# Loading of convolution inputs and kernel strips on the SP queue, regrouped by kernel-generation group

A Trainium2 kernel in raw Bass, reviewed for correctness before it was run.

## The reference

~~~python
import numpy as np
import jax
import jax.numpy as jnp
def _softmax(x, axis=-1):
    return jax.nn.softmax(x, axis=axis)
def _gelu(x):
    return jax.nn.gelu(x, approximate=True)
def _silu(x):
    return jax.nn.silu(x)
def _sigmoid(x):
    return jax.nn.sigmoid(x)
def _layernorm(x, axis=-1, eps=1e-05):
    m = jnp.mean(x, axis=axis, keepdims=True)
    v = jnp.var(x, axis=axis, keepdims=True)
    return (x - m) / jnp.sqrt(v + eps)
def _scatter_add(tgt, idx, src, axis=0):
    return tgt.at[idx].add(src)
def _segment_sum(src, seg, n):
    return jax.ops.segment_sum(src, seg, n)
kernel_name = 'mk_cond_resid_d2_seqx_r8_51c48e'
def setup_inputs(seed: int=0):
    np.random.seed(seed)
    _w = jnp.asarray
    def _rec_inputs():
        import jax
        import jax.numpy as jnp
        _rk = jax.random.key(seed)
        x = -0.0003929 + 0.9999 * jax.random.normal(jax.random.fold_in(_rk, 1), (128, 32, 512), jnp.float32)
        _lenS = 32 - jax.random.randint(jax.random.fold_in(_rk, 7), (128,), 0, max(1, 32 // 4) + 1, jnp.int32)
        _lenS2 = 32 - jax.random.randint(jax.random.fold_in(_rk, 8), (128,), 0, max(1, 32 // 4) + 1, jnp.int32)
        itok_B_78_3631 = jax.random.randint(jax.random.fold_in(_rk, 11), (128,), 78, 454, jnp.int32)
        itok_B_6_15 = jax.random.randint(jax.random.fold_in(_rk, 12), (128,), 6, 16, jnp.int32)
        return (x, itok_B_78_3631, itok_B_6_15)
    x, itok_B_78_3631, itok_B_6_15 = _rec_inputs()
    def _L0_cond_setup():
        import math
        import jax, jax.numpy as jnp
        import numpy as np
        B, H, N, L = (16, 32, 64, 512)
        DT_MIN, DT_MAX = (0.001, 0.1)
        def _get_kernel(log_dt, C, log_A_real, A_imag, length):
            dt = jnp.exp(log_dt)
            Cc = C[..., 0] + 1j * C[..., 1]
            A = -jnp.exp(log_A_real) + 1j * A_imag
            dtA = A * dt[:, None]
            Ct = Cc * (jnp.exp(dtA) - 1.0) / A
            P = dtA[:, :, None] * jnp.arange(length, dtype=jnp.float32)
            K = 2.0 * jnp.einsum('hn,hnl->hl', Ct, jnp.exp(P)).real
            return K
        key = jax.random.key(seed)
        ks = jax.random.split(key, 5)
        u = jax.random.normal(ks[0], (B, H, L), dtype=jnp.float32)
        log_dt = jax.random.uniform(ks[1], (H,), dtype=jnp.float32) * (math.log(DT_MAX) - math.log(DT_MIN)) + math.log(DT_MIN)
        C = jax.random.normal(ks[2], (H, N, 2), dtype=jnp.float32)
        log_A_real = jnp.log(0.5 * jnp.ones((H, N), dtype=jnp.float32))
        A_imag = math.pi * jnp.broadcast_to(jnp.arange(N, dtype=jnp.float32), (H, N))
        D = jax.random.normal(ks[3], (H,), dtype=jnp.float32)
        length = jax.random.randint(ks[4], (B,), 1, L + 1, dtype=jnp.int32)
        return {'u': u, 'log_dt': log_dt, 'C': C, 'log_A_real': log_A_real, 'A_imag': A_imag, 'D': D, 'length': length}
    _L0_cond_all = _L0_cond_setup()
    _L0_cond_in = {k: v for k, v in _L0_cond_all.items() if k in ('log_dt', 'C', 'log_A_real', 'A_imag', 'D')}
    del _L0_cond_all
    def _L1_cond_setup():
        import jax, jax.numpy as jnp
        import numpy as np
        B, S, D_IN, D_OUT = (4, 256, 512, 512)
        RANK, MAX_LORAS = (16, 32)
        key = jax.random.key(seed)
        ks = jax.random.split(key, 6)
        x = jax.random.normal(ks[0], (B, S, D_IN), dtype=jnp.float32)
        adapter_ids = jax.random.randint(ks[1], (B,), 0, MAX_LORAS)
        base_weight = jax.random.normal(ks[2], (D_OUT, D_IN), dtype=jnp.float32) * D_IN ** (-0.5)
        base_bias = jax.random.normal(ks[3], (D_OUT,), dtype=jnp.float32) * 0.01
        lora_A_w = jax.random.normal(ks[4], (MAX_LORAS, RANK, D_IN), dtype=jnp.float32) * D_IN ** (-0.5)
        lora_B_w = jax.random.normal(ks[5], (MAX_LORAS, D_OUT, RANK), dtype=jnp.float32) * RANK ** (-0.5)
        return {'x': x, 'adapter_ids': adapter_ids, 'base_weight': base_weight, 'base_bias': base_bias, 'lora_A_w': lora_A_w, 'lora_B_w': lora_B_w}
    _L1_cond_all = _L1_cond_setup()
    _L1_cond_in = {k: v for k, v in _L1_cond_all.items() if k in ('base_weight', 'base_bias', 'lora_A_w', 'lora_B_w')}
    del _L1_cond_all
    return {'x': x, 'itok_B_78_3631': itok_B_78_3631, 'itok_B_6_15': itok_B_6_15, 'L0_cond_log_dt': _L0_cond_in['log_dt'], 'L0_cond_C': _L0_cond_in['C'], 'L0_cond_log_A_real': _L0_cond_in['log_A_real'], 'L0_cond_A_imag': _L0_cond_in['A_imag'], 'L0_cond_D': _L0_cond_in['D'], 'L1_cond_base_weight': _L1_cond_in['base_weight'], 'L1_cond_base_bias': _L1_cond_in['base_bias'], 'L1_cond_lora_A_w': _L1_cond_in['lora_A_w'], 'L1_cond_lora_B_w': _L1_cond_in['lora_B_w']}
def reference(x, itok_B_78_3631, itok_B_6_15, L0_cond_log_dt, L0_cond_C, L0_cond_log_A_real, L0_cond_A_imag, L0_cond_D, L1_cond_base_weight, L1_cond_base_bias, L1_cond_lora_A_w, L1_cond_lora_B_w):
    import jax
    import jax.numpy as jnp
    def _L0_cond_ref(u, log_dt, C, log_A_real, A_imag, D, length):
        import math
        import jax, jax.numpy as jnp
        import numpy as np
        B, H, N, L = (16, 32, 64, 512)
        DT_MIN, DT_MAX = (0.001, 0.1)
        def _get_kernel(log_dt, C, log_A_real, A_imag, length):
            dt = jnp.exp(log_dt)
            Cc = C[..., 0] + 1j * C[..., 1]
            A = -jnp.exp(log_A_real) + 1j * A_imag
            dtA = A * dt[:, None]
            Ct = Cc * (jnp.exp(dtA) - 1.0) / A
            P = dtA[:, :, None] * jnp.arange(length, dtype=jnp.float32)
            K = 2.0 * jnp.einsum('hn,hnl->hl', Ct, jnp.exp(P)).real
            return K
        Bq, Hq, Lq = u.shape
        K = _get_kernel(log_dt, C, log_A_real, A_imag, Lq)
        n = 2 * Lq
        kf = jnp.fft.rfft(K, n=n)
        uf = jnp.fft.rfft(u, n=n)
        y = jnp.fft.irfft(uf * kf[None], n=n)[..., :Lq]
        y = y + u * D[:, None]
        mask = (jnp.arange(Lq)[None, :] < length[:, None]).astype(u.dtype)
        return y * mask[:, None, :]
    def _L1_cond_ref(x, adapter_ids, base_weight, base_bias, lora_A_w, lora_B_w):
        import jax, jax.numpy as jnp
        import numpy as np
        B, S, D_IN, D_OUT = (4, 256, 512, 512)
        RANK, MAX_LORAS = (16, 32)
        result = jnp.einsum('bsd,od->bso', x, base_weight) + base_bias
        A = lora_A_w[adapter_ids]
        Bw = lora_B_w[adapter_ids]
        h = jnp.einsum('bsd,brd->bsr', x, A)
        lora_out = jnp.einsum('bsr,bor->bso', h, Bw)
        result = result + lora_out
        return result.astype(x.dtype)
    x = x + _L0_cond_ref(x, L0_cond_log_dt, L0_cond_C, L0_cond_log_A_real, L0_cond_A_imag, L0_cond_D, itok_B_78_3631)
    x = x + _L1_cond_ref(x, itok_B_6_15, L1_cond_base_weight, L1_cond_base_bias, L1_cond_lora_A_w, L1_cond_lora_B_w)
    return x
_drawn_inputs = setup_inputs
def setup_inputs(seed=0):
    import zlib
    import numpy as np
    out = dict(_drawn_inputs(seed))
    spreads = {'L0_cond_log_A_real': (-0.6931471824645996, 0.2)}
    factors = {'L1_cond_base_bias': 8.0}
    for name, (base, spread) in spreads.items():
        noise = np.random.default_rng([zlib.crc32(name.encode()), seed]).standard_normal(out[name].shape)
        drawn = base * np.exp(spread * noise) if base else spread * noise
        out[name] = jnp.asarray(drawn.astype(out[name].dtype))
    for name, factor in factors.items():
        out[name] = (out[name] * factor).astype(out[name].dtype)
    return out
~~~

## The kernel before

This version failed with a semaphore race:

~~~text
SemaphoreRace: SP (I-2709) waits for semaphore $126 k_stored >= 24, which can be met part-way through Activation (I-1323) (incremented it to 32): on hardware the wait may pass before all of it has landed.
~~~

~~~python
import math
from contextlib import ExitStack
import concourse.bass as bass
from concourse import mybir
F32 = mybir.dt.float32
F32R = mybir.dt.float32r
I32 = mybir.dt.int32
ALU = mybir.AluOpType
ACT = mybir.ActivationFunctionType
P = 128
NB, NH, L = 128, 32, 512
NS = 64
LC = L // P
AD, R = 32, 16
NA, NC = 16, 32
BT = P // NH
NT = NB // BT
BR = BT * R
PAD = P + L
assert NA * NC == L and 2 * NS == P
TWO_PI_HI = 6.28125
TWO_PI_LO = 2 * math.pi - TWO_PI_HI
PI = 3.1415925
ROUND = 1.5 * 2.0 ** 23
G = 8
NG = NH // G
NF = 2 * NA + NC
LOG2_E = 1 / math.log(2)
LN2_HI = 0.693359375
LN2_LO = math.log(2) - LN2_HI
XS = 4
CS = 2
ZS = 4
KS = 2
TS = 2
BS = XS
OS = XS
assert TS == CS
def build(nc, x_conv, x_tile, params, table, d_row, length, ids_row, w_t, bias, a_t, b_rows, out):
    ctx = ExitStack()
    with ctx:
        def sb(name, shape, dt=F32):
            return ctx.enter_context(nc.sbuf_tensor(name, shape, dt))
        def pb(name, shape):
            return ctx.enter_context(nc.psum_tensor(name, shape, F32))
        def sem(name):
            return ctx.enter_context(nc.semaphore(name))
        k_pad = nc.dram_tensor("k_pad", (NH, PAD), F32, kind="Internal").ap()
        par = sb("par", [P, 5, NH])
        tab = sb("tab", [P, 3, NF])
        dt = sb("dt", [P, NH])
        ea = sb("ea", [P, NH])
        zr = sb("zr", [P, NH])
        zi = sb("zi", [P, NH])
        ez = sb("ez", [P, NH])
        ex = sb("ex", [P, 4, NH])
        ex_i = sb("ex_i", [P, NH], I32)
        an = sb("an", [P, 2, 2, NH])
        cs = sb("cs", [P, 2, NH])
        sm = sb("sm", [P, 10, NH])
        mag = sb("mag", [P, NH, NA + NC])
        ang = sb("ang", [P, G, NF])
        trn = sb("trn", [P, G, NF])
        red = sb("red", [P, G, NF])
        sines = sb("sines", [P, G, NF])
        gg = sb("gg", [P, KS, G, NA])
        g2 = sb("g2", [P, G, NA])
        ee = sb("ee", [P, KS, G, NC])
        k_sb = sb("k_sb", [NA, KS, G * NC])
        d_sb = sb("d_sb", [1, NH * NC])
        row0 = sb("row0", [1, NA])
        zero = sb("zero", [NH, P])
        pos = sb("pos", [P, LC, NB], I32)
        len_sb = sb("len_sb", [P, NB], I32)
        mask = sb("mask", [P, LC, NB])
        x_in = sb("x_in", [P, XS, L])
        strip = sb("strip", [P, XS, L])
        xc_hi = sb("xc_hi", [P, CS, L], F32R)
        xc_lo = sb("xc_lo", [P, CS, L], F32R)
        s_hi = sb("s_hi", [P, CS, L], F32R)
        s_lo = sb("s_lo", [P, CS, L], F32R)
        z_all = sb("z_all", [P, LC, NB, NH])
        w_sb = sb("w_sb", [P, LC, L])
        w_hi = sb("w_hi", [P, LC, L], F32R)
        w_lo = sb("w_lo", [P, LC, L], F32R)
        eye = sb("eye", [P, P])
        a_raw = sb("a_raw", [P, AD, LC * R])
        a_hl = sb("a_hl", [P, AD, 2, LC * R], F32R)
        ids = sb("ids", [1, NB], I32)
        id_f = sb("id_f", [1, 2, NB])
        ag = sb("ag", [P, TS, LC, 2, BT, R], F32R)
        own = sb("own", [BR, BT, NH])
        bias_sb = sb("bias_sb", [P, L])
        x_t = sb("x_t", [P, TS, L])
        x_hi = xc_hi[:, :, :].rearrange("p s (c n) -> p s c n", c=LC)
        x_lo = xc_lo[:, :, :].rearrange("p s (c n) -> p s c n", c=LC)
        b_raw = x_in[0:BR, :, :]
        o_sb = strip
        b_hl = sb("b_hl", [P, TS, L], F32R)
        h_b = sb("h_b", [BR, TS, P])
        h_s = sb("h_s", [BR, TS, P])
        h_m = sb("h_m", [BR, TS, P])
        h_hi = sb("h_hi", [P, TS, P], F32R)
        h_lo = sb("h_lo", [BR, TS, P], F32R)
        k_ps = pb("k_ps", [P, KS, L])
        z_ps = pb("z_ps", [P, ZS, L])
        y_ps = pb("y_ps", [P, TS, L])
        h_ps = z_ps
        par_in, table_in, d_in, len_in, ids_in = (sem(n) for n in ("par_in", "table_in", "d_in", "len_in", "ids_in"))
        w_in, a_in, bias_in = sem("w_in"), sem("a_in"), sem("bias_in")
        x_landed = [sem(f"x_landed{s}") for s in range(XS)]
        strip_landed = [sem(f"strip_landed{s}") for s in range(XS)]
        xt_landed = [sem(f"xt_landed{s}") for s in range(TS)]
        b_landed = [sem(f"b_landed{s}") for s in range(BS)]
        stored = [sem(f"stored{s}") for s in range(OS)]
        k_stored, pad_stored = sem("k_stored"), sem("pad_stored")
        pool_step, dve_step = sem("pool_step"), sem("dve_step")
        pos_ready, zeroed, ea_ready, zr_ready, ez_ready = (
            sem(n) for n in ("pos_ready", "zeroed", "ea_ready", "zr_ready", "ez_ready"))
        den_ready, exponents, mags, angle_ready, cs_ready, ct_ready = (
            sem(n) for n in ("den_ready", "exponents", "mags", "angle_ready", "cs_ready", "ct_ready"))
        reduced, sines_ready, factors, k_done, k_copied = (
            sem(n) for n in ("reduced", "sines_ready", "factors", "k_done", "k_copied"))
        conv_done, z_masked = sem("conv_done"), sem("z_masked")
        x1_done = sem("x1_done")
        xc_hi_done, xc_lo_done, s_hi_done, s_lo_done = (
            sem(n) for n in ("xc_hi_done", "xc_lo_done", "s_hi_done", "s_lo_done"))
        w_eye, w_hi_done, w_split = sem("w_eye"), sem("w_hi_done"), sem("w_split")
        a_hi_done, a_split, ids_ready, own_ready = sem("a_hi_done"), sem("a_split"), sem("ids_ready"), sem("own_ready")
        gathered = sem("gathered")
        xhi_done, xlo_done, bhi_done, blo_done = sem("xhi_done"), sem("xlo_done"), sem("bhi_done"), sem("blo_done")
        h_done, hb_done, hs_done, hm_done, hhi_done, hlo_done = (
            sem(n) for n in ("h_done", "hb_done", "hs_done", "hm_done", "hhi_done", "hlo_done"))
        base_done, y_done, o_done = sem("base_done"), sem("y_done"), sem("o_done")
        block = ctx.enter_context(nc.Block())
        @block.sync
        def _(sp):
            sp.dma_start(par[:, :, :], params).then_inc(par_in, 16)
            sp.dma_start(tab[:, :, :], table).then_inc(table_in, 16)
            sp.dma_start(d_sb[:, :], d_row).then_inc(d_in, 16)
            sp.dma_start(ids[:, :], ids_row).then_inc(ids_in, 16)
            sp.wait_ge(zeroed, 1)
            sp.dma_start(k_pad[:, 0:P], zero[:, :]).then_inc(pad_stored, 16)
            sp.dma_start(len_sb[:, :], length.to_broadcast((P, NB))).then_inc(len_in, 16)
            def load_x(h, s):
                sp.dma_start(x_in[:, s, :], x_conv[h]).then_inc(x_landed[s], 16)
            def load_strip(h, s):
                row = k_pad[bass.ds(h, 1), 1:1 + L]
                src = bass.AP(tensor=row.tensor, offset=row.offset, ap=[[1, P], [1, L]])
                sp.dma_start(strip[:, s, :], src).then_inc(strip_landed[s], 16)
            for s in range(XS):
                load_x(s, s)
            sp.dma_start(a_raw[:, :, :], a_t).then_inc(a_in, 16)
            sp.dma_start(w_sb[:, :, :], w_t).then_inc(w_in, 16)
            sp.dma_start(bias_sb[:, :], bias.to_broadcast((P, L))).then_inc(bias_in, 16)
            sp.wait_ge(pad_stored, 16)
            sp.wait_ge(k_stored, 16)
            for s in range(XS):
                load_strip(s, s)
            with sp.Fori(1, NH // XS) as lap:
                sp.wait_ge(k_stored, lap * 8 + 16)
                for s in range(XS):
                    h = lap * XS + s
                    sp.wait_ge(xc_lo_done, h + (1 - XS))
                    load_x(h, s)
                    sp.wait_ge(s_lo_done, h + (1 - XS))
                    load_strip(h, s)
            sp.wait_ge(ids_ready, 1)
            def load_b(t, s):
                for q in range(BT):
                    i = sp.value_load(ids[0:1, bass.ds(t * BT + q, 1)], min_val=0, max_val=AD - 1)
                    sp.dma_start(b_raw[R * q:R * (q + 1), s, :],
                                 b_rows[bass.ds(i * R, R), :]).then_inc(b_landed[s], 16)
            def load_x_tile(t, s):
                sp.dma_start(x_t[:, s, :], x_tile[t]).then_inc(xt_landed[s], 16)
            def store(t, s):
                sp.wait_ge(o_done, t + 1)
                sp.dma_start(out[bass.ds(t * P, P), :], o_sb[:, s, :]).then_inc(stored[s], 16)
            for t in range(TS):
                load_x_tile(t, t)
            sp.wait_ge(xc_lo_done, NH)
            for t in range(BS):
                load_b(t, t)
            for t in range(TS, BS):
                sp.wait_ge(xlo_done, t + (1 - TS))
                load_x_tile(t, t % TS)
            with sp.Fori(1, NT // BS) as lap:
                for s in range(BS):
                    t = lap * BS + s
                    sp.wait_ge(bhi_done, t + (1 - BS))
                    sp.wait_ge(blo_done, t + (1 - BS))
                    load_b(t, s)
                    sp.wait_ge(xlo_done, t + (1 - TS))
                    load_x_tile(t, s % TS)
                    store(t - BS, s)
            for s in range(OS):
                store(NT - OS + s, s)
            for s in range(OS):
                sp.wait_ge(stored[s], 16 * (NT // OS))
        @block.gpsimd
        def _(pool):
            steps = [0]
            def link(ins):
                steps[0] += 1
                ins.then_inc(pool_step, 1)
                pool.wait_ge(pool_step, steps[0])
            g = nc.gpsimd
            link(g.memset(zero[:, :], 0.0))
            g.memset(row0[:, :], 0.0).then_inc(zeroed, 1)
            pool.wait_ge(zeroed, 1)
            g.memset(row0[:, 0:1], 1.0).then_inc(zeroed, 1)
            g.iota(pos[:, :, :], pattern=[[P, LC], [0, NB]], base=0, channel_multiplier=1).then_inc(pos_ready, 1)
            link(g.memset(eye[:, :], 0.0))
            link(g.affine_select(out=eye[:, :], in_=eye[:, :], compare_op=ALU.not_equal, fill=1.0,
                                 base=0, pattern=[[-1, P]], channel_multiplier=1))
            link(g.memset(own[:, :, :], 1.0))
            link(g.affine_select(out=own[:, :, :], in_=own[:, :, :], compare_op=ALU.is_ge, fill=0.0, base=0,
                                 pattern=[[-R, BT], [0, NH]], channel_multiplier=1))
            g.affine_select(out=own[:, :, :], in_=own[:, :, :], compare_op=ALU.is_ge, fill=0.0, base=R - 1,
                            pattern=[[R, BT], [0, NH]], channel_multiplier=-1).then_inc(own_ready, 1)
            pool.wait_ge(own_ready, 1)
            pool.wait_ge(table_in, 16)
            pool.wait_ge(zr_ready, 1)
            g.tensor_tensor(mag[:, :, :], zr[:, :].unsqueeze(2).to_broadcast((P, NH, NA + NC)),
                            tab[:, 0, NA:NF].unsqueeze(1).to_broadcast((P, NH, NA + NC)),
                            ALU.mult).then_inc(exponents, 1)
            pool.wait_ge(exponents, 1)
            nr, ni, t1, t2, qr, qi = (sm[:, k, :] for k in range(6))
            den, cr, ci = sm[:, 6, :], sm[:, 7, :], sm[:, 8, :]
            ai, c_re, c_im = par[:, 1, :], par[:, 2, :], par[:, 3, :]
            pool.wait_ge(ez_ready, 1)
            pool.wait_ge(cs_ready, 1)
            pool.wait_ge(den_ready, 1)
            link(g.tensor_tensor(nr, ez[:, :], cs[:, 0, :], ALU.mult))
            link(g.tensor_scalar(nr, nr, -1.0, 2.0, ALU.add, ALU.mult))
            link(g.tensor_tensor(ni, ez[:, :], cs[:, 1, :], ALU.mult))
            link(g.tensor_scalar(ni, ni, 2.0, None, ALU.mult))
            link(g.tensor_tensor(t1, nr, ea[:, :], ALU.mult))
            link(g.tensor_tensor(t2, ni, ai, ALU.mult))
            link(g.tensor_tensor(t2, t2, t1, ALU.subtract))
            link(g.tensor_tensor(qr, t2, den, ALU.mult))
            link(g.tensor_tensor(t1, ni, ea[:, :], ALU.mult))
            link(g.tensor_tensor(t2, nr, ai, ALU.mult))
            link(g.tensor_tensor(t2, t2, t1, ALU.add))
            link(g.tensor_tensor(qi, t2, den, ALU.mult))
            link(g.tensor_tensor(t1, c_re, qr, ALU.mult))
            link(g.tensor_tensor(t2, c_im, qi, ALU.mult))
            link(g.tensor_tensor(cr, t1, t2, ALU.add))
            link(g.tensor_tensor(t1, c_re, qi, ALU.mult))
            link(g.tensor_tensor(t2, c_im, qr, ALU.mult))
            g.tensor_tensor(ci, t2, t1, ALU.subtract).then_inc(ct_ready, 1)
            pool.wait_ge(ct_ready, 1)
            pool.wait_ge(ids_in, 16)
            link(g.tensor_copy(id_f[:, 1, :], ids[:, :]))
            link(g.tensor_scalar(id_f[:, 0, :], id_f[:, 1, :], 0.0, float(AD), ALU.is_lt, ALU.mult))
            link(g.tensor_tensor(id_f[:, 1, :], id_f[:, 1, :], id_f[:, 0, :], ALU.add))
            link(g.tensor_scalar(id_f[:, 0, :], id_f[:, 1, :], 0.0, float(AD - 1), ALU.max, ALU.min))
            g.tensor_copy(ids[:, :], id_f[:, 0, :]).then_inc(ids_ready, 1)
            pool.wait_ge(ids_ready, 1)
            pool.wait_ge(w_in, 16)
            for c in range(LC):
                d = w_sb[:, c, c * P:(c + 1) * P]
                g.tensor_tensor(d, d, eye[:, :], ALU.add).then_inc(w_eye, 1)
            pool.wait_ge(w_eye, LC)
            pool.wait_ge(a_hi_done, 1)
            nc.gpsimd.tensor_tensor(a_hl[:, :, 1, :], a_raw[:, :, :], a_hl[:, :, 0, :].bitcast(F32),
                                    ALU.subtract).then_inc(a_split, 1)
            pool.wait_ge(w_hi_done, 1)
            pool.wait_ge(w_eye, LC)
            nc.gpsimd.tensor_tensor(w_lo[:, :, :], w_sb[:, :, :], w_hi[:, :, :].bitcast(F32),
                                    ALU.subtract).then_inc(w_split, 1)
            pool.wait_ge(a_split, 1)
            def split_x(h, s):
                pool.wait_ge(xc_hi_done, h + 1)
                g.tensor_tensor(xc_lo[:, s % CS, :], x_in[:, s, :], xc_hi[:, s % CS, :].bitcast(F32),
                                ALU.subtract).then_inc(xc_lo_done, 1)
            with pool.Fori(0, NH // XS) as lap:
                for s in range(XS):
                    split_x(lap * XS + s, s)
            def gather(t, s):
                for q in range(BT):
                    i = pool.value_load(ids[0:1, bass.ds(t * BT + q, 1)], min_val=0, max_val=AD - 1)
                    src = a_hl[:, bass.ds(i, 1), :, :].bitcast(F32).rearrange("p o e (c r) -> p (o e) c r", c=LC)
                    last = g.tensor_copy(ag[:, s, :, :, q, :].rearrange("p c e r -> p e c r"), src)
                last.then_inc(gathered, 1)
            for t in range(TS):
                gather(t, t)
            with pool.Fori(1, NT // TS) as lap:
                for s in range(TS):
                    pool.wait_ge(h_done, lap * TS + (s + 1 - TS))
                    gather(lap * TS + s, s)
        @block.scalar
        def _(act):
            act.wait_ge(par_in, 16)
            nc.scalar.activation(ea[:, :], par[:, 0, :], ACT.Exp).then_inc(ea_ready, 1)
            act.wait_ge(exponents, 1)
            nc.scalar.activation(mag[:, :, :], mag[:, :, :], ACT.Exp).then_inc(mags, 1)
            act.wait_ge(angle_ready, 1)
            nc.scalar.activation(cs[:, :, :], an[:, 0, :, :], ACT.Sin).then_inc(cs_ready, 1)
            def group_sines(k):
                act.wait_ge(reduced, k + 1)
                nc.scalar.activation(sines[:, :, :], red[:, :, :], ACT.Sin).then_inc(sines_ready, 1)
            def group_store(k):
                s = k % KS
                act.wait_ge(k_done, k + 1)
                if k >= KS:
                    act.wait_ge(k_stored, 16 * (k - 1))
                nc.scalar.activation(k_sb[:, s, :], k_ps[0:NA, s, 0:G * NC], ACT.Copy).then_inc(k_copied, 1)
                act.wait_ge(k_copied, k + 1)
                if k >= 1:
                    act.wait_ge(k_stored, 16 * k)
                act.dma_start(k_pad[k * G:(k + 1) * G, P:PAD].rearrange("h (a c) -> a h c", a=NA),
                              k_sb[:, s, :].rearrange("a (h c) -> a h c", c=NC)).then_inc(k_stored, 16)
            def split(h, s, lap, first):
                act.wait_ge(x_landed[s], 16 * (lap + 1))
                if not first:
                    act.wait_ge(conv_done, h + (1 - CS))
                act.activation(xc_hi[:, s % CS, :], x_in[:, s, :], ACT.Copy).then_inc(xc_hi_done, 1)
                act.wait_ge(strip_landed[s], 16 * (lap + 1))
                act.activation(s_hi[:, s % CS, :], strip[:, s, :], ACT.Copy).then_inc(s_hi_done, 1)
            group_sines(0)
            act.wait_ge(a_in, 16)
            nc.scalar.activation(a_hl[:, :, 0, :], a_raw[:, :, :], ACT.Copy).then_inc(a_hi_done, 1)
            group_store(0)
            group_sines(1)
            act.wait_ge(w_eye, LC)
            nc.scalar.activation(w_hi[:, :, :], w_sb[:, :, :], ACT.Copy).then_inc(w_hi_done, 1)
            group_store(1)
            for h in range(2 * G):
                split(h, h % XS, h // XS, h < CS)
                k, i = h // G + 2, h % G
                if i == 4:
                    group_sines(k)
                if i == 7:
                    group_store(k)
            with act.Fori(2 * G // XS, NH // XS) as lap:
                for s in range(XS):
                    split(lap * XS + s, s, lap, False)
            def tile_in(t, s, first):
                act.wait_ge(x1_done, t + 1)
                if not first:
                    act.wait_ge(base_done, t + (1 - TS))
                act.activation(x_hi[:, s % TS, :, :].rearrange("p c n -> p (c n)"), x_t[:, s % TS, :],
                               ACT.Copy).then_inc(xhi_done, 1)
            def tile_b(t, s, lap, first):
                act.wait_ge(b_landed[s % BS], 16 * BT * (lap + 1))
                if not first:
                    act.wait_ge(y_done, t + (1 - TS))
                act.activation(b_hl[0:BR, s % TS, :], b_raw[:, s % BS, :], ACT.Copy).then_inc(bhi_done, 1)
            def tile_hb(t, s):
                act.wait_ge(h_done, t + 1)
                act.activation(h_b[:, s % TS, :], h_ps[BR:P, s % TS, 0:P], ACT.Copy).then_inc(hb_done, 1)
            def tile_h(t, s, first):
                tile_hb(t, s)
                act.wait_ge(hm_done, t + 1)
                if not first:
                    act.wait_ge(y_done, t + (1 - TS))
                for o in (0, BR):
                    act.activation(h_hi[o:o + BR, s % TS, :], h_m[:, s % TS, :], ACT.Copy).then_inc(hhi_done, 1)
            tile_in(0, 0, True)
            tile_b(0, 0, 0, True)
            for t in range(1, BS):
                tile_in(t, t, t < TS)
                tile_h(t - 1, t - 1, t - 1 < TS)
                tile_b(t, t, 0, t < TS)
            with act.Fori(1, NT // BS) as lap:
                for s in range(BS):
                    t = lap * BS + s
                    tile_in(t, s, False)
                    tile_h(t - 1, s + BS - 1, False)
                    tile_b(t, s, lap, False)
            tile_h(NT - 1, BS - 1, False)
        @block.vector
        def _(dve):
            steps = [0]
            def link(ins):
                steps[0] += 1
                ins.then_inc(dve_step, 1)
                dve.wait_ge(dve_step, steps[0])
            V = nc.vector
            def exp(dst, x):
                c, k, r, q = (ex[:, n, :] for n in range(4))
                link(V.tensor_scalar(c, x, -87.3, 88.0, ALU.max, ALU.min))
                link(V.tensor_scalar(k, c, LOG2_E, ROUND, ALU.mult, ALU.add))
                link(V.tensor_scalar(k, k, -ROUND, None, ALU.add))
                link(V.scalar_tensor_tensor(r, k, -LN2_HI, c, ALU.mult, ALU.add))
                link(V.scalar_tensor_tensor(r, k, -LN2_LO, r, ALU.mult, ALU.add))
                link(V.tensor_scalar(ex_i[:, :], k, 127.0, 2.0 ** 23, ALU.add, ALU.mult))
                link(V.tensor_scalar(q, r, 1 / 5040, None, ALU.mult))
                for n in range(6, 0, -1):
                    link(V.scalar_tensor_tensor(q, q, 1 / math.factorial(n), r, ALU.add, ALU.mult))
                return V.scalar_tensor_tensor(dst, q, 1.0, ex_i[:, :].bitcast(F32), ALU.add, ALU.mult)
            dve.wait_ge(par_in, 16)
            link(exp(dt[:, :], par[:, 4, :]))
            dve.wait_ge(ea_ready, 1)
            V.scalar_tensor_tensor(zr[:, :], ea[:, :], -1.0, dt[:, :], ALU.mult, ALU.mult).then_inc(zr_ready, 1)
            link(V.tensor_tensor(zi[:, :], par[:, 1, :], dt[:, :], ALU.mult))
            for n, turns in ((0, 0.25), (1, 0.0)):
                V.tensor_scalar(an[:, 1, n, :], zi[:, :], 1 / (2 * math.pi), turns, ALU.mult,
                                ALU.add).then_inc(dve_step, 1)
            steps[0] += 2
            dve.wait_ge(dve_step, steps[0])
            turns, angle = an[:, 1, :, :], an[:, 0, :, :]
            link(V.tensor_scalar(turns, turns, ROUND, -ROUND, ALU.add, ALU.add))
            link(V.scalar_tensor_tensor(angle, turns, -TWO_PI_HI, zi[:, :].unsqueeze(1).to_broadcast((P, 2, NH)),
                                        ALU.mult, ALU.add))
            link(V.scalar_tensor_tensor(angle, turns, -TWO_PI_LO, angle, ALU.mult, ALU.add))
            link(V.tensor_scalar(an[:, 0, 0, :], an[:, 0, 0, :], math.pi / 2, None, ALU.add))
            V.tensor_scalar(angle, angle, -PI, PI, ALU.max, ALU.min).then_inc(angle_ready, 1)
            dve.wait_ge(zr_ready, 1)
            exp(ez[:, :], zr[:, :]).then_inc(ez_ready, 1)
            ai, den = par[:, 1, :], sm[:, 6, :]
            link(V.tensor_tensor(sm[:, 9, :], ea[:, :], ea[:, :], ALU.mult))
            link(V.tensor_tensor(den, ai, ai, ALU.mult))
            link(V.tensor_tensor(den, den, sm[:, 9, :], ALU.add))
            V.reciprocal(den, den).then_inc(den_ready, 1)
            cr, ci = sm[:, 7, :], sm[:, 8, :]
            l_col = tab[:, 0, :].unsqueeze(1).to_broadcast((P, G, NF))
            turn_col = tab[:, 1, :].unsqueeze(1).to_broadcast((P, G, NF))
            phase_col = tab[:, 2, :].unsqueeze(1).to_broadcast((P, G, NF))
            def group(k):
                hs, s = slice(k * G, (k + 1) * G), k % KS
                wide = lambda a, n: a[:, hs].unsqueeze(2).to_broadcast((P, G, n))
                def angles():
                    link(V.tensor_tensor(ang[:, :, :], wide(zi, NF), l_col, ALU.mult))
                def whole_turns():
                    link(V.scalar_tensor_tensor(trn[:, :, :], ang[:, :, :], 1 / (2 * math.pi), turn_col,
                                                ALU.mult, ALU.add))
                    link(V.tensor_scalar(trn[:, :, :], trn[:, :, :], ROUND, -ROUND, ALU.add, ALU.add))
                def reduce_hi():
                    if k:
                        dve.wait_ge(sines_ready, k)
                    link(V.scalar_tensor_tensor(red[:, :, :], trn[:, :, :], -TWO_PI_HI, ang[:, :, :],
                                                ALU.mult, ALU.add))
                def reduce_lo():
                    link(V.scalar_tensor_tensor(red[:, :, :], trn[:, :, :], -TWO_PI_LO, red[:, :, :],
                                                ALU.mult, ALU.add))
                def bound():
                    link(V.tensor_tensor(red[:, :, :], red[:, :, :], phase_col, ALU.add))
                    V.tensor_scalar(red[:, :, :], red[:, :, :], -PI, PI, ALU.max, ALU.min).then_inc(reduced, 1)
                def multiply():
                    dve.wait_ge(ct_ready, 1)
                    dve.wait_ge(sines_ready, k + 1)
                    if k >= KS:
                        dve.wait_ge(k_done, k + 1 - KS)
                    link(V.tensor_tensor(gg[:, s, :, :], sines[:, :, 0:NA], wide(cr, NA), ALU.mult))
                    link(V.tensor_tensor(g2[:, :, :], sines[:, :, NA:2 * NA], wide(ci, NA), ALU.mult))
                    link(V.tensor_tensor(gg[:, s, :, :], gg[:, s, :, :], g2[:, :, :], ALU.add))
                def scale():
                    dve.wait_ge(mags, 1)
                    V.tensor_tensor(gg[:, s, :, :], gg[:, s, :, :], mag[:, hs, 0:NA], ALU.mult).then_inc(factors, 1)
                    V.tensor_tensor(ee[:, s, :, :], sines[:, :, 2 * NA:NF], mag[:, hs, NA:NA + NC],
                                    ALU.mult).then_inc(factors, 1)
                return [angles, whole_turns, reduce_hi, reduce_lo, bound, multiply, scale]
            dve.wait_ge(table_in, 16)
            for k in range(2):
                for do in group(k):
                    do()
                if k == 0:
                    dve.wait_ge(pos_ready, 1)
                    dve.wait_ge(len_in, 16)
                    link(V.tensor_tensor(mask[:, :, :], pos[:, :, :],
                                         len_sb[:, :].unsqueeze(1).to_broadcast((P, LC, NB)), ALU.is_lt))
            m2 = mask[:, :, :].rearrange("p c b -> p (c b)")
            def split(h, s):
                dve.wait_ge(s_hi_done, h + 1)
                V.tensor_tensor(s_lo[:, s % CS, :], strip[:, s, :], s_hi[:, s % CS, :].bitcast(F32),
                                ALU.subtract).then_inc(s_lo_done, 1)
            def head(h, s):
                dve.wait_ge(conv_done, h + 1)
                V.tensor_tensor(z_all[:, :, :, bass.ds(h, 1)].rearrange("p c b o -> p (c b o)"),
                                z_ps[:, s % ZS, :], m2, ALU.mult).then_inc(z_masked, 1)
            for h in range(2 * G):
                split(h, h % XS)
                if h:
                    head(h - 1, h - 1)
                if h % G < 7:
                    group(h // G + 2)[h % G]()
            with dve.Fori(2 * G // XS, NH // XS) as lap:
                for s in range(XS):
                    split(lap * XS + s, s)
                    head(lap * XS + s - 1, s - 1)
            head(NH - 1, NH - 1)
            def tile_x1(t, s, lap):
                dve.wait_ge(xt_landed[s % TS], 16 * (lap + 1))
                xt = x_t[:, s % TS, :].rearrange("p (c n) -> p c n", c=LC)
                V.tensor_tensor(xt, xt, z_all[:, :, bass.ds(t * BT, BT), :].rearrange("p c b h -> p c (b h)"),
                                ALU.add).then_inc(x1_done, 1)
            def tile_in(t, s, first):
                dve.wait_ge(xhi_done, t + 1)
                if not first:
                    dve.wait_ge(base_done, t + (1 - TS))
                V.tensor_tensor(x_lo[:, s % TS, :, :].rearrange("p c n -> p (c n)"), x_t[:, s % TS, :],
                                x_hi[:, s % TS, :, :].rearrange("p c n -> p (c n)").bitcast(F32),
                                ALU.subtract).then_inc(xlo_done, 1)
            def tile_b(t, s, first):
                dve.wait_ge(bhi_done, t + 1)
                if not first:
                    dve.wait_ge(y_done, t + (1 - TS))
                V.tensor_tensor(b_hl[BR:P, s % TS, :], b_raw[:, s % BS, :],
                                b_hl[0:BR, s % TS, :].bitcast(F32), ALU.subtract).then_inc(blo_done, 1)
            def tile_h(t, s, first):
                dve.wait_ge(h_done, t + 1)
                dve.wait_ge(hb_done, t + 1)
                V.tensor_tensor(h_s[:, s % TS, :], h_ps[0:BR, s % TS, 0:P], h_b[:, s % TS, :],
                                ALU.add).then_inc(hs_done, 1)
                dve.wait_ge(hs_done, t + 1)
                V.tensor_tensor(h_m[:, s % TS, :], h_s[:, s % TS, :],
                                own[:, :, :].rearrange("p b h -> p (b h)"), ALU.mult).then_inc(hm_done, 1)
                dve.wait_ge(hhi_done, 2 * t + 2)
                if not first:
                    dve.wait_ge(y_done, t + (1 - TS))
                V.tensor_tensor(h_lo[:, s % TS, :], h_m[0:BR, s % TS, :],
                                h_hi[0:BR, s % TS, :].bitcast(F32), ALU.subtract).then_inc(hlo_done, 1)
            def tile_out(t, s, lap, first):
                dve.wait_ge(y_done, t + 1)
                if not first:
                    dve.wait_ge(stored[s % OS], 16 * lap)
                V.tensor_tensor(o_sb[:, s % OS, :], y_ps[:, s % TS, :], bias_sb[:, :],
                                ALU.add).then_inc(o_done, 1)
            dve.wait_ge(own_ready, 1)
            dve.wait_ge(bias_in, 16)
            dve.wait_ge(z_masked, NH)
            def step(t, s, lap, free, out_free):
                last = isinstance(t, int) and t >= NT
                if not isinstance(t, int) or t >= 2:
                    tile_out(t - 2, s - 2, lap if s >= 2 else lap - 1, out_free)
                if not last:
                    tile_x1(t, s, lap * (OS // TS) + s // TS)
                    tile_in(t, s, free)
                if not isinstance(t, int) or 1 <= t <= NT:
                    tile_h(t - 1, s - 1, isinstance(t, int) and t - 1 < TS)
                if not last:
                    tile_b(t, s, free)
            for s in range(OS):
                step(s, s, 0, s < TS, True)
            for s in range(2):
                step(OS + s, s, 1, False, True)
            for s in range(2, OS):
                step(OS + s, s, 1, False, False)
            with dve.Fori(2, NT // OS) as lap:
                for s in range(OS):
                    step(lap * OS + s, s, lap, False, False)
            for s in range(2):
                step(NT + s, s, NT // OS, False, False)
        @block.tensor
        def _(pe):
            pe.wait_ge(d_in, 16)
            pe.wait_ge(zeroed, 2)
            def group(k):
                s = k % KS
                pe.wait_ge(factors, 2 * (k + 1))
                if k >= KS:
                    pe.wait_ge(k_copied, k + 1 - KS)
                nc.tensor.matmul(k_ps[0:NA, s, 0:G * NC], row0[:, :], d_sb[:, k * G * NC:(k + 1) * G * NC],
                                 start=True, stop=False)
                for i in range(G):
                    last = nc.tensor.matmul(k_ps[0:NA, s, i * NC:(i + 1) * NC], gg[:, s, i, :], ee[:, s, i, :],
                                            start=False, stop=(i == G - 1))
                last.then_inc(k_done, 1)
            def head(h, s, first):
                pe.wait_ge(xc_lo_done, h + 1)
                pe.wait_ge(s_lo_done, h + 1)
                if not first:
                    pe.wait_ge(z_masked, h + (1 - ZS))
                terms = [(m, t, x) for m in range(LC) for t, x in ((s_hi, xc_hi), (s_hi, xc_lo), (s_lo, xc_hi))]
                for n, (m, t, x) in enumerate(terms):
                    last = nc.tensor.matmul(z_ps[:, s % ZS, m * P:L], t[:, s % CS, m * P:(m + 1) * P],
                                            x[:, s % CS, 0:L - m * P], start=(n == 0), stop=(n == len(terms) - 1))
                last.then_inc(conv_done, 1)
            group(0)
            group(1)
            for h in range(2 * G):
                head(h, h % XS, h < ZS)
                if h % G == 6:
                    group(h // G + 2)
            with pe.Fori(2 * G // XS, NH // XS) as lap:
                for s in range(XS):
                    head(lap * XS + s, s, False)
            def tile(t, s, first):
                s %= TS
                pe.wait_ge(gathered, t + 1)
                pe.wait_ge(xhi_done, t + 1)
                pe.wait_ge(xlo_done, t + 1)
                if not first:
                    pe.wait_ge(hs_done, t + (1 - TS))
                terms = [(c, x) for c in range(LC) for x in (x_hi, x_lo)]
                for n, (c, x) in enumerate(terms):
                    last = nc.tensor.matmul(h_ps[:, s, 0:P], ag[:, s, c, :, :, :].rearrange("p e b r -> p (e b r)"),
                                            x[:, s, c, :], start=(n == 0), stop=(n == len(terms) - 1))
                last.then_inc(h_done, 1)
                if not first:
                    pe.wait_ge(o_done, t + (1 - TS))
                terms = [(c, x, w) for c in range(LC) for x, w in ((x_hi, w_hi), (x_hi, w_lo), (x_lo, w_hi))]
                for n, (c, x, w) in enumerate(terms):
                    last = nc.tensor.matmul(y_ps[:, s, :], x[:, s, c, :], w[:, c, :], start=(n == 0), stop=False)
                last.then_inc(base_done, 1)
                pe.wait_ge(bhi_done, t + 1)
                pe.wait_ge(blo_done, t + 1)
                pe.wait_ge(hhi_done, 2 * t + 2)
                pe.wait_ge(hlo_done, t + 1)
                nc.tensor.matmul(y_ps[:, s, :], h_hi[:, s, :], b_hl[:, s, :], start=False, stop=False)
                nc.tensor.matmul(y_ps[:, s, :], h_lo[:, s, :], b_hl[0:BR, s, :],
                                 start=False, stop=True).then_inc(y_done, 1)
            pe.wait_ge(z_masked, NH)
            pe.wait_ge(w_hi_done, 1)
            pe.wait_ge(w_split, 1)
            for t in range(TS):
                tile(t, t, True)
            with pe.Fori(1, NT // TS) as lap:
                for s in range(TS):
                    tile(lap * TS + s, s, False)
def kernel(**inputs):
    import numpy as np
    import concourse.bacc as bacc
    from concourse.bass_utils import run_bass_kernel_spmd
    g = {k: np.asarray(v) for k, v in inputs.items()}
    def both(a):
        return np.concatenate([a.T, a.T], axis=0)
    c = g["L0_cond_C"]
    params = np.stack([both(g["L0_cond_log_A_real"]), both(g["L0_cond_A_imag"]), both(c[..., 0]), both(c[..., 1]),
                       np.broadcast_to(g["L0_cond_log_dt"][None, :], (P, NH))], axis=1)
    table = np.zeros((P, 3, NF), np.float32)
    table[:, 0] = np.concatenate([NC * np.arange(NA), NC * np.arange(NA), np.arange(NC)])
    for half, phases in enumerate(((0.25, 0.5, 0.25), (0.0, 0.25, 0.5))):
        turns = np.repeat(phases, (NA, NA, NC))
        table[half * NS:(half + 1) * NS, 1] = turns
        table[half * NS:(half + 1) * NS, 2] = 2 * math.pi * turns
    d_row = np.zeros((NH, NC), g["L0_cond_D"].dtype)
    d_row[:, 0] = g["L0_cond_D"]
    arrays = {
        "x_conv": g["x"].transpose(1, 2, 0).reshape(NH, LC, P, NB).transpose(0, 2, 1, 3)[:, ::-1].reshape(NH, P, L),
        "x_tile": g["x"].reshape(NT, P, LC, P).transpose(0, 3, 2, 1).reshape(NT, P, L),
        "params": params,
        "table": table,
        "d_row": d_row.reshape(1, NH * NC),
        "length": g["itok_B_78_3631"].reshape(1, NB),
        "ids_row": g["itok_B_6_15"].reshape(1, NB),
        "w_t": g["L1_cond_base_weight"].T.reshape(LC, P, L).transpose(1, 0, 2),
        "bias": g["L1_cond_base_bias"].reshape(1, L),
        "a_t": g["L1_cond_lora_A_w"].reshape(AD, R, LC, P).transpose(3, 0, 2, 1).reshape(P, AD, LC * R),
        "b_rows": g["L1_cond_lora_B_w"].transpose(0, 2, 1).reshape(AD * R, L),
    }
    arrays = {k: np.ascontiguousarray(v) for k, v in arrays.items()}
    nc = bacc.Bacc("TRN2", target_bir_lowering=False, num_devices=1)
    args = [nc.dram_tensor(k, a.shape, mybir.dt.from_np(a.dtype), kind="ExternalInput").ap()
            for k, a in arrays.items()]
    args.append(nc.dram_tensor("out", (NB * NH, L), F32, kind="ExternalOutput").ap())
    build(nc, *args)
    r = run_bass_kernel_spmd(nc, [arrays], core_ids=[0])
    return r.results[0]["out"].reshape(NB, NH, L)
~~~

## The change

The SP queue feeds each of the 32 convolution heads with an input tile and a Toeplitz strip read back from the DRAM scratch `k_pad`, which the Activation queue fills eight heads at a time. The loads are now arranged by those groups. Heads 4 to 7 follow the first group's store directly, and a loop over groups 1 to 3 waits for the whole store of its group before loading that group's eight heads. Every wait on `k_stored` is thereby a multiple of a full DMA increment, and the four-slot rings for `x_in` and `strip` stay as they were.

~~~diff
--- before.py
+++ after.py
@@ -156,16 +156,19 @@
             sp.wait_ge(pad_stored, 16)
             sp.wait_ge(k_stored, 16)
             for s in range(XS):
                 load_strip(s, s)
-            with sp.Fori(1, NH // XS) as lap:
-                sp.wait_ge(k_stored, lap * 8 + 16)
-                for s in range(XS):
-                    h = lap * XS + s
-                    sp.wait_ge(xc_lo_done, h + (1 - XS))
-                    load_x(h, s)
-                    sp.wait_ge(s_lo_done, h + (1 - XS))
-                    load_strip(h, s)
+            def load_head(h, s):
+                sp.wait_ge(xc_lo_done, h + (1 - XS))
+                load_x(h, s)
+                sp.wait_ge(s_lo_done, h + (1 - XS))
+                load_strip(h, s)
+            for h in range(XS, G):
+                load_head(h, h % XS)
+            with sp.Fori(1, NG) as k:
+                sp.wait_ge(k_stored, k * 16 + 16)
+                for i in range(G):
+                    load_head(k * G + i, i % XS)
             sp.wait_ge(ids_ready, 1)
             def load_b(t, s):
                 for q in range(BT):
                     i = sp.value_load(ids[0:1, bass.ds(t * BT + q, 1)], min_val=0, max_val=AD - 1)
~~~

## The check

The check is the build for the chip, then a run in the instruction-level simulator with its race detector on. The run must end, and the outputs must be finite and agree with the reference within bounds. The ways it can end:

A. it passes
B. a data race: two accesses to the same memory (SBUF, PSUM or DRAM) that nothing orders, a PSUM bank conflict among them
C. a semaphore race: a wait that different increments can meet, or an increment or clear that is not ordered with a wait and can change what the wait sees
D. deadlock or hang: instructions wait on each other for ever, whether the build finds the cycle, the simulator stops, or the run times out
E. NaN or inf turns up in an output or on the way
F. wrong values: finite, but they differ from the reference by more than the check allows
G. a read of memory that was never written or still holds another tile's data, or an access out of bounds
H. the build refuses the kernel: no space, an operand or instruction that the hardware rules do not allow, or a check of the builder such as low-precision accumulation
I. the chip stops the program with an error

## The review, before the run

**`k_stored`, the semaphore the change is about.** Activation adds 16 in each of four `group_store` calls, 64 in all. `act.wait_ge(k_stored, 16 * k)` precedes the store of group k, so only one store is in flight at a time. The Trainium skill ("DMA: Bandwidth & Descriptors") says that only the full increment of 16 means the data has landed.
- SP now waits for 16, then `k * 16 + 16` for k = 1, 2, 3, which is 32, 48 and 64.
- Each value is reached only when store k has completed, because store k+1 cannot be issued earlier. The old values 24, 40 and 56 are gone.

**Coverage of `k_pad`.** Heads 0–7 need group 0 (16), 8–15 need 32, 16–23 need 48, 24–31 need 64. A strip reads elements 1 to 639 of row h, since 1+127+511 = 639 and `PAD` = 640, so it never touches a neighbouring row. The zero columns are covered by `pad_stored`.

**Trip counts.** 4 heads in the prelude, 4 in `range(XS, G)`, and 3 × 8 in the loop make 32. The slot `i % XS` equals h % 4 because G = 8 is a multiple of 4. The largest h is 3·8+7 = 31.

**Deadlock.**
- 32: `group_store(1)` precedes every `split` on Activation.
- 48: `group_store(2)` follows `split(7)`. It needs PE `group(2)` after head 6, which needs DVE `scale` at h = 6, which needs sines issued after `split(4)`. All of these use heads up to 7, already loaded.
- 64: the same chain shifted by eight uses heads up to 15, loaded in trip k = 1.

No load waits on a store that needs that load.

**`x_in` and `strip` rings.** Reloading slot s for head h waits `xc_lo_done >= h-3` and `s_lo_done >= h-3`. These come after Pool and DVE read head h-4, and those reads follow `xc_hi_done` and `s_hi_done`. `x_landed[s]` and `strip_landed[s]` therefore carry one DMA at a time against waits of 16·(lap+1).

**Conv operands.** `xc_hi` and `s_hi` are rewritten after `conv_done >= h-1`, matching two slots. `z_ps` is rewritten after `z_masked >= h-3`, matching four.

**Storage reused in the tile phase.**
- `b_raw` over `x_in`: SP waits `xc_lo_done, NH`.
- `x_hi`/`x_lo` over `xc_hi`/`xc_lo`: the first write follows `x1_done`, which follows `z_masked` = 32 and hence `conv_done` = 32.
- `o_sb` over `strip`: the DVE has passed all of `s_hi_done` by then, and its own wait `z_masked, NH` covers its own reads of `strip`.
- `h_ps` over `z_ps`: PE waits `z_masked, NH`.

**Tile-phase counts.**
- `b_landed` gets 4 × 16 per tile against 64·(lap+1), and the next load waits `bhi_done` and `blo_done`.
- `hhi_done` gets two per tile against 2t+2.
- `stored[s]` is awaited at 16·lap, and at 112 for tiles 30 and 31, matching seven earlier stores. The final wait is 128.
- `xt_landed` uses lap·2 + s//2, which is t//2.
- DVE `step(t)` order (out t-2, in t, h t-1, b t) agrees with Activation and PE, with no cycle found. SP's `store(t - BS, s)` needs only DVE step t-2.

**PSUM.** 2+4+2 banks fill all eight. Each accumulation starts with a matmul covering every column later added to. Activation and DVE reads of one `h_ps` slot are ordered by `hb_done`, and PE rewrites it after `hs_done`.

**Layouts and numerics.** The reversed `x_conv` with `strip[p, j] = K[p+j-127]` gives lag m·128+i-q. The phase tables give Re·Re − Im·Im, and the signs of `cr` and `ci` check. Sine arguments are clamped inside ±π. The `own` mask keeps rows 16b..16b+15. The identity folded into `w_sb` supplies the residual. Hi/lo products drop only lo·lo.

**Build.** The new loop uses the same expression and slice forms as the old one, with eight bodies instead of four. SP register use grows slightly, still below the tile loop's by estimate.

**Least trusted.** The tile phase after `sp.wait_ge(ids_ready, 1)`, because the earlier run stopped before it. `gather` also signals only on its last copy, relying on in-order Pool completion; every core runs its queue in order, so this holds.

Chances: A 82%, B 3%, C 4%, D 3%, E 1%, F 3%, G 1%, H 2%, I 1%.

Forecast: A.

## The result

The version passed the check.

## Why

**The changed waits.** The four `group_store` calls each add 16 to `k_stored`. The line `act.wait_ge(k_stored, 16 * k)` stands before store k for k ≥ 1, so store k is issued only when the earlier ones have landed.
- SP now waits for 16, and then `k * 16 + 16` gives 32, 48 and 64.
- Each number is reached only by the last increment of one store, because the next store cannot yet be in flight.

The Trainium skill ("DMA: Bandwidth & Descriptors") says that only the full 16 means all data has landed.

The earlier run decides this point. It stopped on `k_stored >= 24`, and `lap * 8 + 16` gives 24 only at lap 1. The store that raises the count from 16 to 32 could satisfy that wait half done. The new version passes with the race detector on.

**The total.** The highest wait, 64, equals the four stores together. The old formula would have reached 7·8 + 16 = 72 at lap 7, a value that four stores cannot produce. SP would have waited there for ever (not run, because the race was reported first). The regrouping removes this as well.

**Rows against stores.** Trip k loads heads 8k to 8k+7, exactly the rows that store k writes. Had the wait been `k * 16`, trip 1 would have been free at 16. It could then have read rows 8–15 while store 1 was still writing them (not run).

**Heads 4 to 7.** `for h in range(XS, G)` loads them straight after the first four, since group 0 holds rows 0–7. If this loop were missing, `load_head(8, 0)` would wait for `xc_lo_done >= 5`. Only heads 0–3 would have been split, so the count would stand at 4. Activation's `split(4, …)` would wait for `x_landed[0] >= 32`, and the two would hold each other (not run).

**No cycle through the stores.** Store 1 precedes every `split` on Activation. Store 2 follows `split` of head 7 and needs PE `group(2)`, placed after head 6. All those heads are loaded before SP waits for 32, and so before it waits for 48. Store 3 needs heads up to 15, which trip 1 loads before the wait for 64 in trip 3.

**The four-slot rings.** G = 8 is a multiple of XS = 4, so `i % XS` is the slot of head 8k+i. Head h overwrites `x_in` after `xc_lo_done >= h - 3` and `strip` after `s_lo_done >= h - 3`. Those increments come from Pool and DVE after they read head h−4, and each follows Activation's read through `xc_hi_done` or `s_hi_done`. Each landing semaphore therefore has one DMA in flight. With a G that is not a multiple of XS, `i % XS` would name another head's slot.

**The tile phase.** It was not changed. SP's wait for 24 comes before its tile loads in program order, so the earlier report says nothing about that phase. This run covers it: the waits end, nothing races, and the values agree.

**What the evidence does not settle.** A pass does not show how near the outputs came to the bounds. No run leaves out single waits, so it is not shown which of them are needed and which are redundant.

## On a chip

No chip run is shown. The pass leaves open how close the outputs come to the bounds; this kernel relies on the activation tables for `ACT.Exp` and `ACT.Sin`, for which the Trainium skill ("ScalarE: Activation LUTs") gives generation budgets of 400 ULP for exp and 4 for sin, not exact results. The DMA ordering rests on full counts of 16 with one transfer in flight per semaphore, as the code arranges; the exception is `b_landed`, where the four transfers of a tile are in flight together and the wait is for all 64.

## The review in hindsight

The forecast was right. The step that decided it was under `k_stored`: "Each value is reached only when store k has completed, because store k+1 cannot be issued earlier." It ties SP's numbers to Activation's own wait, and that is what separates this version from the reported race. The deadlock paragraph then placed stores 2 and 3 in code order and counted which heads they need.

There is one real flaw. "The old values 24, 40 and 56 are gone" does not list every bad value. The old loop ran laps 1 to 7, so its formula also gives 72, although the review had just counted "64 in all". Comparing the last trip with that total shows a second fault in the version before, a wait that can never be met, hidden behind the race. The omission did not affect the verdict, because the new maximum is 64.

The remark that register use stays below the tile loop's was only an estimate. The build confirms that the kernel is accepted, not the comparison.

## What to carry to other kernels

When a loop waits on a DMA semaphore with a formula in the trip number, write out every value. Each should be a multiple of a full increment that one finished transfer reaches, and the last should not exceed the total ever added. Check too that the producer waits for its previous transfer before issuing the next on the same semaphore, or that the wait counts every transfer then in flight on it, as the waits on `b_landed` do. If loads are regrouped to match the producer's batches, recount the heads, the ring slots and which loads each later store depends on.
